# Transformer block: two attentions plus shared and top-4 routed experts

A Trainium2 kernel in Tile, and a series of changes to it. Each change is traced through the code, then its result is given.

The kernel normalises 1,024 token rows, then runs 64 attention units (two kinds, 16 heads, two batches) in one software-pipelined Python loop that loads, splits, projects, scores and evacuates different units in each iteration. Apart from the rank counts, matrix operands are split into fp16 high and low halves, and three matmuls per product accumulate in fp32 PSUM. A generator, background(), holds the norm transposes, the routing, the scatter, the shared expert and the 63 routed expert tiles; step() advances it between attention stages. Tiles share slots by tag in the pool wk, and dependencies follow the order in which the code reads and writes each tile, with manual dependencies from every scatter to the loads of scattered rows.

## The inputs

The reference program's inputs, by name, type and shape:

~~~text
L0_attn_x: float32 [2, 512, 256]
L0_attn_W_Q: float32 [16, 256, 128]
L0_attn_W_K: float32 [16, 256, 128]
L0_attn_W_V: float32 [16, 256, 128]
L0_attn_W_O: float32 [16, 128, 256]
L0_attn_b_Q: float32 [16, 128]
L0_attn_b_K: float32 [16, 128]
L0_attn_b_V: float32 [16, 128]
L0_attn_b_O: float32 [256]
L0_ffn_ln1_w: float32 [256]
L0_ffn_ln2_w: float32 [256]
L0_ffn_wq: float32 [256, 2048]
L0_ffn_wk: float32 [256, 512]
L0_ffn_wv: float32 [256, 512]
L0_ffn_wo: float32 [2048, 256]
L0_ffn_gate_w: float32 [32, 256]
L0_ffn_bias_e: float32 [32]
L0_ffn_weg: float32 [32, 256, 128]
L0_ffn_weu: float32 [32, 256, 128]
L0_ffn_wed: float32 [32, 128, 256]
L0_ffn_wsg: float32 [256, 128]
L0_ffn_wsu: float32 [256, 128]
L0_ffn_wsd: float32 [128, 256]
~~~

## The kernel

This version passes the check below.

~~~python
from contextlib import ExitStack
import concourse.bass as bass
import concourse.tile as tile
from concourse import mybir
from concourse.masks import make_identity
from concourse._compat import with_exitstack
F32 = mybir.dt.float32
F16 = mybir.dt.float16
I32 = mybir.dt.int32
U32 = mybir.dt.uint32
AF = mybir.ActivationFunctionType
ALU = mybir.AluOpType
AX = mybir.AxisListType
PSUM = bass.MemoryType.PSUM
DRAM = bass.MemoryType.DRAM
B, S, D = 2, 512, 256
NH, DH = 16, 128
NT = B * S // 128
NE, TOPK, DI = 32, 4, 128
NSLOT = 63
SW = 16.0
PSC = 64.0
CEXP = 1.0 / (SW * SW * DH ** 0.5)
BIG = 1.0e9 / CEXP
@with_exitstack
def block_kernel(ctx, tc, x_d, wa_d, wf_d, wall_d, wsh_d, rows_d, cols_d, gate_d, trig_d, tri_d, out_d):
    nc = tc.nc
    pe, act, dve, pool, sp = nc.tensor, nc.scalar, nc.vector, nc.gpsimd, nc.sync
    cst = ctx.enter_context(tc.tile_pool(name="cst", bufs=1))
    wk = ctx.enter_context(tc.tile_pool(name="wk", bufs=2))
    ps_s = ctx.enter_context(tc.tile_pool(name="ps_s", bufs=3, space=PSUM))
    ps_z = ctx.enter_context(tc.tile_pool(name="ps_z", bufs=2, space=PSUM))
    ps_m = ctx.enter_context(tc.tile_pool(name="ps_m", bufs=3, space=PSUM))
    dram = ctx.enter_context(tc.tile_pool(name="dram", bufs=1, space=DRAM))
    def mtile(name):
        return ps_m.tile([128, 512], F32, tag="m", name=name)
    def mm(out, l, r, first, last):
        pe.matmul(out, lhsT=l, rhs=r, start=first, stop=last)
    def mm3(out, pairs):
        n = len(pairs)
        for i, (lh, ll, rh, rl) in enumerate(pairs):
            mm(out, lh, rh, i == 0, False)
            mm(out, lh, rl, False, False)
            mm(out, ll, rh, False, i == n - 1)
    x_sb = cst.tile([128, NT, D], F32, name="x_sb")
    for h in range(2):
        sp.dma_start(out=x_sb[:, 4 * h:4 * h + 4, :], in_=x_d[512 * h:512 * h + 512, :].rearrange("(t p) d -> p t d", p=128))
    cols = cst.tile([128, 50], F32, name="cols")
    sp.dma_start(out=cols, in_=cols_d)
    rawkv, rawh = {}, {}
    def load_kv(g):
        rawkv[g] = wk.tile([128, 512], F32, tag="mxs", name=f"rawkv{g}", bufs=3)
        sp.dma_start(out=rawkv[g], in_=wf_d[g, :, 0:512])
    def load_head(kind, h):
        t = wk.tile([128, 1024], F32, tag="raw", name=f"raw{kind}{h}", bufs=4)
        if kind == "f":
            o = 512 + 512 * (h % 4)
            sp.dma_start(out=t, in_=wf_d[h // 4, :, o:o + 1024])
            rawh[kind, h] = t[:, 0:512]
            rawh[kind, h + 1] = t[:, 512:1024]
        else:
            sp.dma_start(out=t, in_=wa_d[h])
            rawh[kind, h] = t
    load_kv(0)
    load_head("f", 0)
    trig = wk.tile([128, 1024], F32, tag="trig", name="trig", bufs=1)
    sp.dma_start(out=trig, in_=trig_d)
    tri = cst.tile([128, 256], F32, name="tri")
    sp.dma_start(out=tri, in_=tri_d)
    rows = cst.tile([128, 2 * D + NE], F32, name="rows")
    sp.dma_start(out=rows, in_=rows_d)
    gate = cst.tile([128, 2, NE], F32, name="gate")
    sp.dma_start(out=gate, in_=gate_d)
    ident = cst.tile([128, 128], F32, name="ident")
    make_identity(nc, ident)
    mask = cst.tile([128, 512], F32, name="mask")
    pool.memset(mask, 0.0)
    dve.tensor_scalar(mask[:, 384:512], tri[:, 0:128], -BIG, None, ALU.mult)
    sutri = cst.tile([128, 128], F16, name="sutri")
    dve.tensor_copy(sutri, tri[:, 128:256])
    ones = cst.tile([128, 128], F16, name="ones")
    dve.memset(ones, 1.0)
    bqk = cst.tile([128, 32], F32, name="bqk")
    dve.tensor_scalar(bqk, cols[:, 0:32], SW, None, ALU.mult)
    bv = cst.tile([128, 16], F32, name="bv")
    dve.tensor_scalar(bv, cols[:, 32:48], PSC, None, ALU.mult)
    zer = cst.tile([128, NE], F32, name="zer")
    pool.memset(zer, 0.0)
    nhalf = cst.tile([128, 8], F32, name="nhalf")
    pool.memset(nhalf, -0.5)
    xg = dram.tile([NSLOT * 128, 2 * D], F16, name="xg")
    yg = dram.tile([NSLOT * 128, D], F32, name="yg")
    NPB = 3
    phl = [cst.tile([128, 2, 13, 128], F16, name=f"phl{i}") for i in range(NPB)]
    for t in phl:
        pool.memset(t[:, :, 1:3, :], 0.0)
        pool.memset(t[:, :, 5, :], 0.0)
    xn = cst.tile([128, NT, D], F32, name="xn")
    rms = wk.tile([128, NT, D], F32, tag="rows8", name="rms", bufs=1)
    xnT = cst.tile([128, 2, 2, B * S], F16, name="xnT")
    rT = cst.tile([128, 2, 2, B * S], F16, name="rT")
    acc = x_sb
    def ln_half(b):
        t4 = slice(4 * b, 4 * b + 4)
        st = wk.tile([128, 4, 6], F32, tag="st", name=f"st{b}")
        mv = wk.tile([128, 4, 2], F32, tag="mv", name=f"mv{b}")
        for t in range(4):
            dve.bn_stats(st[:, t, :], x_sb[:, 4 * b + t, :])
            dve.bn_aggr(mv[:, t, :], st[:, t, :])
        rs = wk.tile([128, 4], F32, tag="rs", name=f"rs{b}")
        dve.tensor_scalar(rs, mv[:, :, 1], 1e-5, None, ALU.add)
        pool.tensor_tensor(rs, rs, nhalf[:, 0:4], ALU.pow)
        ms = wk.tile([128, 4], F32, tag="ms", name=f"ms{b}")
        for t in range(4):
            dve.tensor_scalar(xn[:, 4 * b + t, :], x_sb[:, 4 * b + t, :], mv[:, t, 0:1], rs[:, t:t + 1], ALU.subtract, ALU.mult)
            sq = wk.tile([128, D], F32, tag="w2", name=f"sq{b}{t}", bufs=6)
            act.activation(sq, xn[:, 4 * b + t, :], AF.Square, accum_out=ms[:, t:t + 1])
        dve.tensor_scalar(ms, ms, 1.0 / D, 1e-6, ALU.mult, ALU.add)
        pool.tensor_tensor(ms, ms, nhalf[:, 0:4], ALU.pow)
        for t in range(4):
            dve.tensor_scalar(rms[:, 4 * b + t, :], xn[:, 4 * b + t, :], ms[:, t:t + 1], None, ALU.mult)
    def transpose_rows(dst, halves, t):
        sp.dma_start_transpose(dst.rearrange("p i k t -> p (i k) t")[:, :, 128 * t:128 * t + 128], halves.rearrange("p i d -> p (i d)"))
    def transpose_half(src, dst, b):
        for kt in range(2):
            p = mtile(f"tp{b}{kt}")
            for t in range(4):
                pe.transpose(p[:, 128 * t:128 * t + 128], src[:, 4 * b + t, 128 * kt:128 * kt + 128], ident)
            hi, lo = dst[:, 0, kt, 512 * b:512 * b + 512], dst[:, 1, kt, 512 * b:512 * b + 512]
            w = cols[:, 48 + kt:49 + kt]
            act.activation(hi, p, AF.Copy, scale=w)
            dve.scalar_tensor_tensor(lo, p, w, hi, ALU.mult, ALU.subtract)
    ln_half(0)
    transpose_half(rms, rT, 0)
    ln_half(1)
    transpose_half(rms, rT, 1)
    def split(raw, name, tag, n, bufs):
        t = wk.tile([128, 2, n], F16, tag=tag, name=name, bufs=bufs)
        dve.tensor_scalar(t[:, 0, :], raw, SW, None, ALU.mult)
        dve.scalar_tensor_tensor(t[:, 1, :], raw, SW, t[:, 0, :], ALU.mult, ALU.subtract)
        return t
    def scores(u, Q, K):
        sums = wk.tile([128, 8], F32, tag="sums", name=f"sums{u}", bufs=4)
        banks = [ps_s.tile([128, 512], F32, tag="s", name=f"s{u}_0"), None, None]
        P = [None] * 4
        def prod(qt, out):
            n = 128 * (qt + 1)
            q = slice(128 * qt, 128 * qt + 128)
            mm3(out, [(Q[:, 0, q], Q[:, 1, q], K[:, 0, 0:n], K[:, 1, 0:n])])
        def soft(qt, s):
            n = 128 * (qt + 1)
            p = wk.tile([128, n], F32, tag=f"p{qt}", name=f"p{u}_{qt}", bufs=2)
            dve.tensor_tensor_reduce(p[:, 0:n], s, mask[:, 512 - n:512], -CEXP, 3.0e38, ALU.add, ALU.min, sums[:, qt:qt + 1])
            act.activation(p[:, 0:n], p[:, 0:n], AF.Exp, bias=sums[:, qt:qt + 1], scale=-1.0, accum_out=sums[:, 4 + qt:5 + qt])
            P[qt] = p
        prod(3, banks[0])
        soft(3, banks[0])
        banks[1] = ps_s.tile([128, 512], F32, tag="s", name=f"s{u}_1")
        prod(2, banks[1][:, 0:384])
        prod(0, banks[1][:, 384:512])
        soft(2, banks[1][:, 0:384])
        soft(0, banks[1][:, 384:512])
        banks[2] = ps_s.tile([128, 512], F32, tag="s", name=f"s{u}_2")
        prod(1, banks[2][:, 0:256])
        soft(1, banks[2][:, 0:256])
        dve.reciprocal(sums[:, 4:8], sums[:, 4:8])
        hl = phl[u % NPB]
        for qt in (3, 2, 0, 1):
            n = 128 * (qt + 1)
            dve.tensor_scalar(P[qt], P[qt], sums[:, 4 + qt:5 + qt], PSC, ALU.mult, ALU.mult)
            hi, lo = (hl[:, i, 3 * qt:4 * qt + 1, :].rearrange("p k q -> p (k q)") for i in range(2))
            act.activation(hi, P[qt], AF.Copy)
            pool.tensor_tensor(lo, P[qt], hi, ALU.subtract)
        pt = wk.tile([128, 2, 13, 128], F16, tag="pt", name=f"pt{u}", bufs=2)
        sp.dma_start_transpose(pt.rearrange("p i j q -> p (i j) q"), hl.rearrange("p i j k -> p (i j k)"))
        return pt
    def values(u, pt, V, bias):
        z = ps_z.tile([128, 512], F32, tag="z", name=f"z{u}")
        for kt in range(4):
            o = z[:, 128 * kt:512].rearrange("p (a q) -> p a q", q=128)
            ph, pl = (pt[:, i, 4 * kt:10 + kt:3, :] for i in range(2))
            vh, vl = V[:, 0, kt, :], V[:, 1, kt, :]
            mm(o, vh, ph, kt == 0, False)
            mm(o, vh, pl, False, False)
            mm(o, vl, ph, False, kt == 3)
        zT = wk.tile([128, 2, 512], F16, tag="zT", name=f"zT{u}", bufs=10)
        if bias is None:
            act.activation(zT[:, 0, :], z, AF.Copy)
            dve.tensor_tensor(zT[:, 1, :], z, zT[:, 0, :], ALU.subtract)
        else:
            act.activation(zT[:, 0, :], z, AF.Identity, bias=bias)
            dve.scalar_tensor_tensor(zT[:, 1, :], z, bias, zT[:, 0, :], ALU.add, ALU.subtract)
        return zT
    def project_out(name, b, zs, Ws, dst):
        for pr in range(2):
            o = mtile(f"{name}_{pr}")
            for j in range(2):
                q = slice(128 * (2 * pr + j), 128 * (2 * pr + j) + 128)
                mm3(o[:, 256 * j:256 * j + 256],
                    [(z[:, 0, q], z[:, 1, q], W[:, 0, :], W[:, 1, :]) for z, W in zip(zs, Ws)])
            t = 4 * b + 2 * pr
            d = dst[:, t:t + 2, :].rearrange("p a d -> p (a d)")
            dve.scalar_tensor_tensor(d, o, 1.0 / (PSC * SW), d, ALU.mult, ALU.add)
    def proj_T(out, W, off, act_T, b):
        tk = slice(512 * b, 512 * b + 512)
        mm3(out, [(W[:, 0, off + 128 * kt:off + 128 * kt + 128], W[:, 1, off + 128 * kt:off + 128 * kt + 128],
                   act_T[:, 0, kt, tk], act_T[:, 1, kt, tk]) for kt in range(2)])
    def rope(name, ps, tag, bufs):
        t = wk.tile([128, 2, 512], F16, tag=tag, name=name, bufs=bufs)
        a = wk.tile([128, 512], F32, tag="w2", name=name + "a", bufs=6)
        c = wk.tile([128, 512], F32, tag="w2", name=name + "b", bufs=6)
        dve.tensor_tensor(a, ps, trig[:, 0:512], ALU.mult)
        act.activation(c[0:64, :], ps[64:128, :], AF.Copy)
        act.activation(c[64:128, :], ps[0:64, :], AF.Copy)
        dve.tensor_tensor(c, c, trig[:, 512:1024], ALU.mult)
        pool.tensor_tensor(a, a, c, ALU.add)
        act.activation(t[:, 0, :], a, AF.Copy)
        pool.tensor_tensor(t[:, 1, :], a, t[:, 0, :], ALU.subtract)
        return t
    class Unit:
        pass
    def split_kv(g):
        wkv[g] = split(rawkv.pop(g), f"wkv{g}", "mws", 512, 3)
    def split_head(kind, h):
        raw = rawh.pop((kind, h))
        n = 256 if kind == "f" else 768
        whq[kind, h] = split(raw[:, 0:n], f"wq{kind}{h}", "wqkv", n, 3)
        who[kind, h] = split(raw[:, n:n + 256], f"wo{kind}{h}", "wo", 256, 6)
    def proj_v(name, b, W, off, aT):
        ps = mtile(name)
        for kt in range(4):
            tk = slice(512 * b + 128 * kt, 512 * b + 128 * kt + 128)
            mm3(ps[:, 128 * kt:128 * kt + 128],
                [(aT[:, 0, d, tk], aT[:, 1, d, tk], W[:, 0, off + 128 * d:off + 128 * d + 128], W[:, 1, off + 128 * d:off + 128 * d + 128])
                 for d in range(2)])
        V = wk.tile([128, 2, 4, 128], F16, tag="V", name=name + "s", bufs=4)
        vf = V.rearrange("p a k e -> p a (k e)")
        act.activation(vf[:, 0, :], ps, AF.Copy, scale=1.0 / SW)
        dve.scalar_tensor_tensor(vf[:, 1, :], ps, 1.0 / SW, vf[:, 0, :], ALU.mult, ALU.subtract)
        return V
    def attn_qk(name, W, off, b, bias, tag, bufs):
        ps = mtile(name)
        proj_T(ps, W, off, xnT, b)
        t = wk.tile([128, 2, 512], F16, tag=tag, name=name + "s", bufs=bufs)
        act.activation(t[:, 0, :], ps, AF.Identity, bias=bias)
        dve.scalar_tensor_tensor(t[:, 1, :], ps, bias, t[:, 0, :], ALU.add, ALU.subtract)
        return t
    units = []
    for kind in ("f", "a"):
        for g in range(4):
            for hh in range(4):
                for b in range(B):
                    u = Unit()
                    u.kind, u.g, u.b, u.hh, u.h, u.i = kind, g, b, hh, 4 * g + hh, len(units)
                    units.append(u)
    wkv, whq, who = {}, {}, {}
    kvs = {}
    zts = {}
    def stage_load(u):
        if u.b == 0:
            if u.kind == "f":
                if u.hh == 0:
                    load_kv(u.g)
                if u.hh % 2 == 0:
                    load_head("f", u.h)
            else:
                load_head("a", u.h)
    def stage_split(u):
        if u.b == 0:
            if u.kind == "f" and u.hh == 0:
                split_kv(u.g)
            split_head(u.kind, u.h)
    def stage_proj(u):
        W = whq[u.kind, u.h]
        if u.kind == "f":
            if u.hh == 0:
                k_ps = mtile(f"fk{u.i}")
                proj_T(k_ps, wkv[u.g], 0, rT, u.b)
                K = rope(f"fK{u.i}", k_ps, "K", 4)
                kvs[u.g, u.b] = K, proj_v(f"fV{u.i}", u.b, wkv[u.g], 256, rT)
            u.K, u.V = kvs[u.g, u.b]
            q_ps = mtile(f"fq{u.i}")
            proj_T(q_ps, W, 0, rT, u.b)
            u.Q = rope(f"fQ{u.i}", q_ps, "Q", 3)
            u.bias = None
        else:
            h = u.h
            u.Q = attn_qk(f"aQ{u.i}", W, 0, u.b, bqk[:, h:h + 1], "Q", 3)
            u.K = attn_qk(f"aK{u.i}", W, 256, u.b, bqk[:, 16 + h:17 + h], "K", 4)
            u.V = proj_v(f"aV{u.i}", u.b, W, 512, xnT)
            u.bias = bv[:, h:h + 1]
    def stage_values(u):
        zts[u.kind, u.h, u.b] = values(u.i, u.P, u.V, u.bias)
    def stage_out(u):
        hs = range(4 * u.g, 4 * u.g + 4)
        project_out(f"o{u.i}", u.b, [zts[u.kind, h, u.b] for h in hs], [who[u.kind, h] for h in hs], xn if u.kind == "f" else acc)
    x2T = rT
    gateh = cst.tile([128, 2, 2 * NE], F16, name="gateh")
    iota = cst.tile([128, NE], F32, name="iota")
    slot = cst.tile([128, NT, TOPK], I32, name="slot")
    cw = cst.tile([128, NT, TOPK], F32, name="cw")
    widx = cst.tile([128, NSLOT], I32, name="widx")
    jota = cst.tile([128, NSLOT], F32, name="jota")
    pidx = cst.tile([128, 1], F32, name="pidx")
    ioi = cst.tile([128, NSLOT + 1], I32, name="ioi")
    pool.iota(ioi[:, 0:NSLOT], pattern=[[1, NSLOT]], base=0, channel_multiplier=0)
    pool.iota(ioi[:, NSLOT:NSLOT + 1], pattern=[[0, 1]], base=0, channel_multiplier=1)
    dve.tensor_copy(jota, ioi[:, 0:NSLOT])
    dve.tensor_copy(iota, ioi[:, 0:NE])
    dve.tensor_copy(pidx, ioi[:, NSLOT:NSLOT + 1])
    shW = []
    scatters = []
    def bc(ap, shape):
        return ap.to_broadcast(shape)
    def background():
        for t in range(NT):
            halves = wk.tile([128, 2, D], F16, tag="w2", name=f"xh{t}", bufs=6)
            act.activation(halves[:, 0, :], xn[:, t, :], AF.Copy)
            pool.tensor_tensor(halves[:, 1, :], xn[:, t, :], halves[:, 0, :], ALU.subtract)
            transpose_rows(xnT, halves, t)
            yield "norm"
        yield "wait"
        x2hl = wk.tile([128, NT, 2, D], F16, tag="rows8", name="x2hl", bufs=1)
        ms = cst.tile([128, NT], F32, name="ms2")
        for t in range(NT):
            sq = wk.tile([128, D], F32, tag="w2", name=f"sq2{t}", bufs=6)
            act.activation(sq, xn[:, t, :], AF.Square, accum_out=ms[:, t:t + 1])
        dve.tensor_scalar(ms, ms, 1.0 / D, 1e-6, ALU.mult, ALU.add)
        pool.tensor_tensor(ms, ms, nhalf, ALU.pow)
        gf = gate.rearrange("p k e -> p (k e)")
        dve.tensor_scalar(gateh[:, 0, :], gf, SW, None, ALU.mult)
        dve.scalar_tensor_tensor(gateh[:, 1, :], gf, SW, gateh[:, 0, :], ALU.mult, ALU.subtract)
        yield
        for t in range(NT):
            x2 = wk.tile([128, D], F32, tag="w2", name=f"x2{t}", bufs=6)
            dve.scalar_tensor_tensor(x2, xn[:, t, :], ms[:, t:t + 1], rows[:, D:2 * D], ALU.mult, ALU.mult)
            act.activation(x2hl[:, t, 0, :], x2, AF.Copy)
            pool.tensor_tensor(x2hl[:, t, 1, :], x2, x2hl[:, t, 0, :], ALU.subtract)
            transpose_rows(x2T, x2hl[:, t], t)
            if t % 2:
                yield
        lg = mtile("lg")
        for t in range(NT):
            tk = slice(128 * t, 128 * t + 128)
            mm3(lg[:, NE * t:NE * t + NE],
                [(x2T[:, 0, d, tk], x2T[:, 1, d, tk], gateh[:, 0, NE * d:NE * d + NE], gateh[:, 1, NE * d:NE * d + NE]) for d in range(2)])
        yield
        sh = [128, NT, NE]
        four = wk.tile([128, 4, NT, NE], F32, tag="trig", name="four", bufs=1)
        pr, sc, mk, rb = (four[:, i] for i in range(4))
        mx = cst.tile([128, NT], F32, name="mx")
        lg3 = lg[:, 0:NT * NE].rearrange("p (t e) -> p t e", e=NE)
        dve.tensor_reduce(mx, lg3, AX.X, ALU.max)
        dve.tensor_tensor(pr, lg3, bc(mx.unsqueeze(2), sh), ALU.subtract)
        act.activation(pr, pr, AF.Exp, scale=1.0 / SW)
        dve.tensor_reduce(mx, pr, AX.X, ALU.add)
        dve.reciprocal(mx, mx)
        dve.tensor_tensor(pr, pr, bc(mx.unsqueeze(2), sh), ALU.mult)
        dve.tensor_tensor(sc, pr, bc(rows[:, 2 * D:2 * D + NE].unsqueeze(1), sh), ALU.add)
        yield
        m8 = cst.tile([128, NT, 8], F32, name="m8")
        i8 = cst.tile([128, NT, 8], U32, name="i8")
        for t in range(NT):
            dve.max(m8[:, t, :], sc[:, t, :])
            dve.max_index(i8[:, t, :], m8[:, t, :], sc[:, t, :])
        idf = cst.tile([128, NT, TOPK], F32, name="idf")
        dve.tensor_copy(idf, i8[:, :, 0:TOPK])
        yield
        oh = wk.tile([128, NT, TOPK, NE], F32, tag="raw", name="oh", bufs=4)
        tmp = wk.tile([128, NT, TOPK, NE], F32, tag="raw", name="ohtmp", bufs=4)
        for k in range(TOPK):
            dve.tensor_tensor(oh[:, :, k, :], bc(iota.unsqueeze(1), sh), bc(idf[:, :, k:k + 1], sh), ALU.is_equal)
        dve.tensor_tensor(mk, oh[:, :, 0, :], oh[:, :, 1, :], ALU.add)
        dve.tensor_tensor(mk, mk, oh[:, :, 2, :], ALU.add)
        mk16 = cst.tile(sh, F16, name="mk16")
        dve.tensor_tensor(mk16, mk, oh[:, :, 3, :], ALU.add)
        cum16 = cst.tile([128, NT + 1, NE], F16, name="cum16")
        dve.memset(cum16[:, 0, :], 0.0)
        for t in range(NT):
            dve.tensor_tensor(cum16[:, t + 1, :], cum16[:, t, :], mk16[:, t, :], ALU.add)
        yield
        rk = mtile("rk")
        mm(rk[:, 0:NT * NE], sutri, mk16.rearrange("p t e -> p (t e)"), True, False)
        mm(rk[:, 0:NT * NE], ones, cum16[:, 0:NT, :].rearrange("p t e -> p (t e)"), False, True)
        mm(rk[:, NT * NE:NT * NE + NE], ones, cum16[:, NT, :], True, True)
        ci = cst.tile([128, NE], I32, name="ci")
        dve.tensor_scalar(ci, rk[:, NT * NE:NT * NE + NE], 127.0, None, ALU.add)
        ni = cst.tile([128, NE], I32, name="ni")
        dve.tensor_scalar(ni, ci, 7, None, ALU.arith_shift_right)
        nf = cst.tile([128, NE], F32, name="nf")
        dve.tensor_copy(nf, ni)
        cum = cst.tile([128, NE], F32, name="cumt")
        dve.tensor_tensor_scan(cum, nf, zer, 0.0, ALU.add, ALU.add)
        base = cst.tile([128, NE], F32, name="base")
        dve.tensor_tensor(base, cum, nf, ALU.subtract)
        dve.tensor_scalar(base, base, 128.0, None, ALU.mult)
        dve.tensor_tensor(rb, rk[:, 0:NT * NE].rearrange("p (t e) -> p t e", e=NE), bc(base.unsqueeze(1), sh), ALU.add)
        yield
        for k in range(TOPK):
            dve.tensor_tensor(tmp[:, :, k, :], oh[:, :, k, :], rb, ALU.mult)
        sl = cst.tile([128, NT, TOPK], F32, name="slf")
        dve.tensor_reduce(sl, tmp, AX.X, ALU.add)
        dve.tensor_copy(slot, sl)
        yield
        for t in range(NT):
            for k in range(TOPK):
                i = pool.indirect_dma_start(out=xg[:, :], out_offset=bass.IndirectOffsetOnAxis(ap=slot[:, t, k:k + 1], axis=0),
                                            in_=x2hl[:, t].rearrange("p i d -> p (i d)"), in_offset=None)
                scatters.append(i)
                tc.declare_no_dep(i.ins, group="scatter", reason="disjoint rows")
                tc.add_to_no_dep_group("scatter", i.ins)
            if t % 2:
                yield
        le = wk.tile([128, NSLOT, NE], F16, tag="raw", name="le", bufs=4)
        sj = [128, NSLOT, NE]
        dve.tensor_tensor(le, bc(cum.unsqueeze(1), sj), bc(jota.unsqueeze(2), sj), ALU.is_le)
        yield
        ej = cst.tile([128, NSLOT], F32, name="ej")
        dve.tensor_reduce(ej, le, AX.X, ALU.add)
        dve.tensor_scalar(ej, ej, NE - 1.0, 128.0, ALU.min, ALU.mult)
        dve.tensor_scalar(widx, ej, pidx, None, ALU.add)
        yield
        for k in range(TOPK):
            dve.tensor_tensor(tmp[:, :, k, :], oh[:, :, k, :], pr, ALU.mult)
        dve.tensor_reduce(cw, tmp, AX.X, ALU.add)
        dve.tensor_reduce(mx, cw, AX.X, ALU.add)
        dve.tensor_scalar(mx, mx, 1e-12, None, ALU.max)
        dve.reciprocal(mx, mx)
        dve.tensor_tensor(cw, cw, bc(mx.unsqueeze(2), [128, NT, TOPK]), ALU.mult)
        dve.tensor_scalar(cw, cw, 1.0 / SW, None, ALU.mult)
        yield
        af, xf = acc.rearrange("p t d -> p (t d)"), xn.rearrange("p t d -> p (t d)")
        for t in range(NT):
            dve.tensor_tensor(acc[:, t, :], acc[:, t, :], rows[:, 0:D], ALU.add)
        for i in range(4):
            c = slice(512 * i, 512 * i + 512)
            pool.tensor_tensor(af[:, c], af[:, c], xf[:, c], ALU.add)
        yield "acc"
        raws = wk.tile([128, 1024], F32, tag="raw", name="rawsh", bufs=4)
        sp.dma_start(out=raws[:, 0:768], in_=wsh_d)
        shW.append(split(raws[:, 0:768], "wshs", "mws", 768, 3))
        for b in range(B):
            yield from shared(b)
        yield "moe"
        pairs = [tuple(range(j, min(j + 2, NSLOT))) for j in range(0, NSLOT, 2)]
        loaded = 0
        for d, js in enumerate(pairs):
            while loaded < min(d + 2, len(pairs)):
                moe_load(pairs[loaded])
                loaded += 1
            yield from moe_tiles(js)
        yield "combine"
        for t in range(NT):
            for k in range(TOPK):
                yt = wk.tile([128, D], F32, tag="w2", name=f"yt{t}{k}", bufs=6)
                pool.indirect_dma_start(out=yt, out_offset=None, in_=yg[:, :],
                                        in_offset=bass.IndirectOffsetOnAxis(ap=slot[:, t, k:k + 1], axis=0))
                dve.scalar_tensor_tensor(acc[:, t, :], yt, cw[:, t, k:k + 1], acc[:, t, :], ALU.mult, ALU.add)
            yield
    def swiglu(name, g_ps, u_ps, n):
        th = wk.tile([128, 512], F32, tag="w2", name=name + "t", bufs=6)[:, 0:n]
        act.activation(th, g_ps, AF.Tanh, scale=0.5 / SW)
        dve.scalar_tensor_tensor(th, th, 1.0, g_ps, ALU.add, ALU.mult)
        dve.scalar_tensor_tensor(th, th, 0.5 / (SW * SW), u_ps, ALU.mult, ALU.mult)
        hs = wk.tile([128, 2, 512], F16, tag="w2", name=name + "s", bufs=6)
        act.activation(hs[:, 0, 0:n], th, AF.Copy)
        pool.tensor_tensor(hs[:, 1, 0:n], th, hs[:, 0, 0:n], ALU.subtract)
        return hs
    def shared(b):
        W = shW[0]
        tk = slice(512 * b, 512 * b + 512)
        ps = []
        for m in range(2):
            p = mtile(f"sh{b}{m}")
            mm3(p, [(W[:, 0, 256 * m + 128 * d:256 * m + 128 * d + 128], W[:, 1, 256 * m + 128 * d:256 * m + 128 * d + 128],
                     x2T[:, 0, d, tk], x2T[:, 1, d, tk]) for d in range(2)])
            ps.append(p)
        hs = swiglu(f"shs{b}", ps[0], ps[1], 512)
        yield
        for pr in range(2):
            o = mtile(f"sho{b}{pr}")
            for j in range(2):
                q = slice(128 * (2 * pr + j), 128 * (2 * pr + j) + 128)
                mm3(o[:, 256 * j:256 * j + 256], [(hs[:, 0, q], hs[:, 1, q], W[:, 0, 512:768], W[:, 1, 512:768])])
            t = 4 * b + 2 * pr
            d = acc[:, t:t + 2, :].rearrange("p a d -> p (a d)")
            dve.scalar_tensor_tensor(d, o, 1.0 / SW, d, ALU.mult, ALU.add)
        yield
    mraw = {}
    def moe_load(js):
        ws = []
        n = 128 * len(js)
        for j in js:
            w = wk.tile([128, 768], F32, tag="mw", name=f"mw{j}", bufs=3)
            pool.indirect_dma_start(out=w, out_offset=None, in_=wall_d,
                                    in_offset=bass.IndirectOffsetOnAxis(ap=widx[:, j:j + 1], axis=0))
            ws.append(w)
        xs = wk.tile([128, 4, 256], F16, tag="mxs", name=f"mxs{js[0]}", bufs=3)
        i = sp.dma_start_transpose(xs[:, :, 0:n], xg[128 * js[0]:128 * js[0] + n, :])
        for sc in scatters:
            tc.add_manual_dep(i.ins, sc.ins.name, mybir.DependencyInfo(mybir.DependencyClass.Sync, mybir.DependencyReason.DATA), reason="scattered rows")
        mraw[js[0]] = (ws, xs)
    def moe_tiles(js):
        n = 128 * len(js)
        ws, xs = mraw.pop(js[0])
        xs = xs.rearrange("p (i k) t -> p i k t", i=2)
        Ws = []
        for j, w in zip(js, ws):
            t = wk.tile([128, 2, 768], F16, tag="mws", name=f"mws{j}", bufs=3)
            pool.tensor_scalar(t[:, 0, :], w, SW, 1.0, ALU.mult, ALU.mult)
            dve.scalar_tensor_tensor(t[:, 1, :], w, SW, t[:, 0, :], ALU.mult, ALU.subtract)
            Ws.append(t)
        gu = mtile(f"mgu{js[0]}")
        for i, W in enumerate(Ws):
            for m in range(2):
                c = slice(128 * i, 128 * i + 128)
                mm3(gu[:, 256 * m + 128 * i:256 * m + 128 * i + 128],
                    [(W[:, 0, 256 * m + 128 * d:256 * m + 128 * d + 128], W[:, 1, 256 * m + 128 * d:256 * m + 128 * d + 128],
                      xs[:, 0, d, c], xs[:, 1, d, c]) for d in range(2)])
        hs = swiglu(f"mh{js[0]}", gu[:, 0:n], gu[:, 256:256 + n], n)
        yield
        y = mtile(f"my{js[0]}")
        for i in range(len(js)):
            c = slice(128 * i, 128 * i + 128)
            mm3(y[:, 256 * i:256 * i + 256], [(hs[:, 0, c], hs[:, 1, c], Ws[i][:, 0, 512:768], Ws[i][:, 1, 512:768])])
        ys = wk.tile([128, 512], F32, tag="w2", name=f"mys{js[0]}", bufs=6)
        act.activation(ys[:, 0:2 * n], y[:, 0:2 * n], AF.Copy)
        j0 = js[0]
        sp.dma_start(out=yg[128 * j0:128 * j0 + n, :].rearrange("(i p) d -> p i d", p=128), in_=ys[:, 0:2 * n].rearrange("p (i d) -> p i d", d=256))
        yield
    zr = wk.tile([128, 1024], F32, tag="raw", name="zr", bufs=4)
    pool.memset(zr, 0.0)
    zh = zr.bitcast(F16)
    for i in range(16):
        n = NSLOT * 128 // 16
        sp.dma_start(out=xg[n * i:n * i + n, :].rearrange("(p r) d -> p (r d)", p=126), in_=zh[0:126, :])
    N = len(units)
    NF = 32
    LAG = 2
    bg = background()
    state = [""]
    def step(n, until=None):
        for _ in range(n):
            if state[0] in ("done", until):
                return
            state[0] = next(bg, "done") or ""
    split_kv(0)
    split_head("f", 0)
    stage_proj(units[0])
    stage_load(units[4])
    for i in range(N + LAG):
        if i < N:
            u = units[i]
            u.P = scores(u.i, u.Q, u.K)
        if i + 6 < N:
            stage_load(units[i + 6])
        if i + 2 < N:
            stage_split(units[i + 2])
        if i + 1 < N:
            stage_proj(units[i + 1])
        if i >= LAG:
            v = units[i - LAG]
            stage_values(v)
            if v.hh == 3:
                if v.kind == "a" and v.g == 3:
                    step(1000)
                stage_out(v)
        if 1 <= i <= 5:
            step(2, "wait")
        if i == NF + LAG - 1:
            step(1)
        if i >= NF + LAG - 1:
            step(4)
    step(1000)
    for t in range(NT):
        sp.dma_start(out=out_d[128 * t:128 * t + 128, :], in_=acc[:, t, :])
def _layout(i):
    import numpy as np
    def c(a):
        return np.ascontiguousarray(a)
    f = {k.replace("L0_", ""): np.asarray(v) for k, v in i.items()}
    heads = [f[k].reshape(16, 2, 128, 128).transpose(0, 2, 1, 3).reshape(16, 128, 256) for k in ("attn_W_Q", "attn_W_K", "attn_W_V")]
    wa = c(np.concatenate(heads + [f["attn_W_O"]], axis=2))
    perm = np.concatenate([np.arange(0, 128, 2), np.arange(1, 128, 2)])
    wq = f["ffn_wq"].reshape(2, 128, 4, 4, 128)[..., perm].transpose(2, 1, 3, 0, 4).reshape(4, 128, 4, 256)
    wk = f["ffn_wk"].reshape(2, 128, 4, 128)[..., perm].transpose(2, 1, 0, 3).reshape(4, 128, 256)
    wv = f["ffn_wv"].reshape(2, 128, 4, 128).transpose(2, 1, 0, 3).reshape(4, 128, 256)
    fo = f["ffn_wo"].reshape(4, 4, 128, 256).transpose(0, 2, 1, 3)
    wf = c(np.concatenate([wk, wv, np.concatenate([wq, fo], axis=3).reshape(4, 128, 2048)], axis=2))
    eg = f["ffn_weg"].reshape(32, 2, 128, 128).transpose(0, 2, 1, 3).reshape(32, 128, 256)
    eu = f["ffn_weu"].reshape(32, 2, 128, 128).transpose(0, 2, 1, 3).reshape(32, 128, 256)
    wall = c(np.concatenate([eg, eu, f["ffn_wed"]], axis=2).reshape(32 * 128, 768))
    sg = f["ffn_wsg"].reshape(2, 128, 128).transpose(1, 0, 2).reshape(128, 256)
    su = f["ffn_wsu"].reshape(2, 128, 128).transpose(1, 0, 2).reshape(128, 256)
    wsh = c(np.concatenate([sg, su, f["ffn_wsd"]], axis=1))
    rows = c(np.broadcast_to(np.concatenate([f["attn_b_O"], f["ffn_ln2_w"], f["ffn_bias_e"]]), (128, 544)))
    cols = c(np.concatenate([f["attn_b_Q"].T, f["attn_b_K"].T, f["attn_b_V"].T, f["ffn_ln1_w"].reshape(2, 128).T], axis=1))
    gate = c(f["ffn_gate_w"].reshape(32, 2, 128).transpose(2, 1, 0))
    inv = (np.float32(1.0) / np.float32(10000.0) ** (np.arange(0, 128, 2, dtype=np.float32) / np.float32(128))).astype(np.float32)
    ang = (np.arange(512, dtype=np.float32)[None, :] * inv[:, None]).astype(np.float32).astype(np.float64)
    cos, sin = np.cos(ang).astype(np.float32), np.sin(ang).astype(np.float32)
    trig = c(np.concatenate([np.concatenate([cos, cos], axis=0), np.concatenate([-sin, sin], axis=0)], axis=1))
    p = np.arange(128)
    tri = c(np.concatenate([p[None, :] > p[:, None], p[:, None] < p[None, :]], axis=1).astype(np.float32))
    return [c(f["attn_x"].reshape(1024, 256)), wa, wf, wall, wsh, rows, cols, gate, trig, tri]
def kernel(**inputs):
    import concourse.bacc as _bacc
    from concourse.bass_utils import run_bass_kernel_spmd as _run
    nc = _bacc.Bacc("TRN2", target_bir_lowering=False, num_devices=1)
    arrays, args = {}, []
    for n, a in enumerate(_layout(inputs)):
        arrays[f"in_{n}_dram"] = a
        args.append(nc.dram_tensor(f"in_{n}_dram", a.shape, mybir.dt.from_np(a.dtype), kind="ExternalInput").ap())
    args.append(nc.dram_tensor("out_0_dram", (B * S, D), F32, kind="ExternalOutput").ap())
    with tile.TileContext(nc) as tc:
        block_kernel(tc, *args)
    r = _run(nc, [arrays], core_ids=[0])
    return r.results[0]["out_0_dram"].reshape(B, S, D)
~~~

## The check

Each version is built for the chip and then run in the instruction-level simulator with its race detector on. The run must end, and the outputs must be finite and agree with the reference within bounds. A version can fail by a data race (a PSUM bank conflict among them), a semaphore race, a deadlock, NaN or inf, wrong values, a read of memory that it has not written, or a refusal by the build. The simulator fills memory that was never written with NaN and refuses most reads of bytes that still belong to an earlier tile. Tile gives a tile its slot at its first write; tiles of one tag take their slots in the order in which the code first writes them, while other ready work may be reordered; a deadlock over slots is found when the kernel is built.

## Change 1, to the kernel above

~~~diff
--- before.py
+++ after.py
@@ -378,7 +378,7 @@
         dve.memset(cum16[:, 0, :], 0.0)
         for t in range(NT):
             dve.tensor_tensor(cum16[:, t + 1, :], cum16[:, t, :], mk16[:, t, :], ALU.add)
-        yield
+        yield 2.0
         rk = mtile("rk")
         mm(rk[:, 0:NT * NE], sutri, mk16.rearrange("p t e -> p (t e)"), True, False)
         mm(rk[:, 0:NT * NE], ones, cum16[:, 0:NT, :].rearrange("p t e -> p (t e)"), False, True)
@@ -395,13 +395,13 @@
         dve.tensor_tensor(base, cum, nf, ALU.subtract)
         dve.tensor_scalar(base, base, 128.0, None, ALU.mult)
         dve.tensor_tensor(rb, rk[:, 0:NT * NE].rearrange("p (t e) -> p t e", e=NE), bc(base.unsqueeze(1), sh), ALU.add)
-        yield
+        yield 2.0
         for k in range(TOPK):
             dve.tensor_tensor(tmp[:, :, k, :], oh[:, :, k, :], rb, ALU.mult)
         sl = cst.tile([128, NT, TOPK], F32, name="slf")
         dve.tensor_reduce(sl, tmp, AX.X, ALU.add)
         dve.tensor_copy(slot, sl)
-        yield
+        yield 2.0
         for t in range(NT):
             for k in range(TOPK):
                 i = pool.indirect_dma_start(out=xg[:, :], out_offset=bass.IndirectOffsetOnAxis(ap=slot[:, t, k:k + 1], axis=0),
@@ -409,8 +409,7 @@
                 scatters.append(i)
                 tc.declare_no_dep(i.ins, group="scatter", reason="disjoint rows")
                 tc.add_to_no_dep_group("scatter", i.ins)
-            if t % 2:
-                yield
+                yield 1.0
         le = wk.tile([128, NSLOT, NE], F16, tag="raw", name="le", bufs=4)
         sj = [128, NSLOT, NE]
         dve.tensor_tensor(le, bc(cum.unsqueeze(1), sj), bc(jota.unsqueeze(2), sj), ALU.is_le)
~~~

The change makes three bare yields in background() return 2.0 and replaces the yield after every second t of the scatter loop with a yield 1.0 after each indirect DMA. Two things are to be checked: whether the four raw slots still serve oh, ohtmp, le and the load_head tiles in their new first-write order without a circular wait, and whether step() treats the numbers as ordinary stops.

Head h of kind "a" fills a raw tile at i = 26 + 2h and `split_head` frees it at i = 30 + 2h. Four steps an iteration put the first write of oh at i = 34 and of ohtmp at i = 35, beside heads 3 and 4. The 32 scatter steps then run from i = 35 to i = 43, and oh and ohtmp are last read in the cw step at i = 44.

Heads 5 to 8, loaded at i = 36, 38, 40 and 42, take the slots of heads 3 to 6, whose splits stand in those same iterations and read no waiting tile. At i = 43 le meets oh, ohtmp, head 7 and head 8. Head 7's split and the cw step need neither le nor head 9, so both can go ahead; le takes one freed slot, head 9 another, and rawsh, also at i = 44, the third. No circle closes.

`state[0] = next(bg, "done") or ""` stores 2.0 or 1.0, and `state[0] in ("done", until)` sees until as None there. The numbers match nothing, so each is an ordinary stop, and the longer generator reaches its last yield at i = 63, before `step(1000)` at i = 64.

Verdict: it passes the check.

Result: the version passed the check.

## Change 2, to the kernel above

~~~diff
--- before.py
+++ after.py
@@ -565,8 +565,8 @@
                 if v.kind == "a" and v.g == 3:
                     step(1000)
                 stage_out(v)
-        if 1 <= i <= 5:
-            step(2, "wait")
+        if i >= 3:
+            step(1, "wait")
         if i == NF + LAG - 1:
             step(1)
         if i >= NF + LAG - 1:
~~~

The change replaces two background steps per iteration for i from 1 to 5 with one step per iteration from i = 3 onward, still bounded by "wait". Two things are to be checked: whether every norm step reads its xn rows before stage_out adds the feed-forward result to them, and whether the steps this call takes after "wait" has been passed leave the later background order valid.

Norm step t copies `xn[:, t, :]` into halves and transposes it into xnT. One step per iteration from i = 3 puts t = 5 at i = 8, t = 6 at i = 9 and t = 7 at i = 10. `stage_out(v)` runs for units[6] (b = 0) at i = 8 and for units[7] (b = 1) at i = 9, above the step call. Through project_out it adds the first head group's output into `xn[:, 0:4, :]`, then `xn[:, 4:8, :]`. Steps 0 to 5 read their rows before that; steps 6 and 7 read theirs after it. Dependencies follow code order, so xnT columns 768 to 1023 receive the changed rows.

The generator reaches "wait" at i = 11, and the call then returns at once until `step(1)` at i = 33. From i = 34 it adds a fifth step per iteration, but one generator keeps its own order, and units[31] has already been through stage_out.

In kind "a", attn_qk and proj_v read xnT. Batch 1, positions 256 to 511, gets queries, keys and values from the wrong input: ordered accesses, wrong numbers.

Verdict: it gives wrong values.

Result: the version gave wrong values.

~~~text
output 0 (2, 512, 256): relative error 3.909e-01 (under 2e-2 is asked for); farthest at (1, 489, 128): -68.25794982910156 for 34.517086029052734
~~~

## Change 3, to the kernel above

~~~diff
--- before.py
+++ after.py
@@ -113,7 +113,7 @@
         ms = wk.tile([128, 4], F32, tag="ms", name=f"ms{b}")
         for t in range(4):
             dve.tensor_scalar(xn[:, 4 * b + t, :], x_sb[:, 4 * b + t, :], mv[:, t, 0:1], rs[:, t:t + 1], ALU.subtract, ALU.mult)
-            sq = wk.tile([128, D], F32, tag="w2", name=f"sq{b}{t}", bufs=6)
+            sq = wk.tile([128, D], F32, tag="w2", name=f"sq{b}{t}", bufs=5)
             act.activation(sq, xn[:, 4 * b + t, :], AF.Square, accum_out=ms[:, t:t + 1])
         dve.tensor_scalar(ms, ms, 1.0 / D, 1e-6, ALU.mult, ALU.add)
         pool.tensor_tensor(ms, ms, nhalf[:, 0:4], ALU.pow)
@@ -171,7 +171,7 @@
             hi, lo = (hl[:, i, 3 * qt:4 * qt + 1, :].rearrange("p k q -> p (k q)") for i in range(2))
             act.activation(hi, P[qt], AF.Copy)
             pool.tensor_tensor(lo, P[qt], hi, ALU.subtract)
-        pt = wk.tile([128, 2, 13, 128], F16, tag="pt", name=f"pt{u}", bufs=2)
+        pt = wk.tile([128, 2, 13, 128], F16, tag="pt", name=f"pt{u}", bufs=3)
         sp.dma_start_transpose(pt.rearrange("p i j q -> p (i j) q"), hl.rearrange("p i j k -> p (i j k)"))
         return pt
     def values(u, pt, V, bias):
~~~

The change asks for five buffers instead of six at the sq tile of ln_half, under tag w2, and three instead of two for pt in scores. Two things are to be checked: whether tag w2 has one valid slot count when its other sites still say bufs=6, and whether a third pt slot of 6,656 bytes per partition fits in SBUF beside everything else.

`ln_half(0)` is the first code to ask for tag w2, and its sq tiles now ask with bufs=5. Eight sq tiles, four per half, do so. transpose_half, split_kv and split_head use other tags. Next comes `stage_proj(units[0])`, where units[0] has kind "f" and hh = 0, so it calls rope for K. There `a = wk.tile([128, 512], F32, tag="w2", name=name + "a", bufs=6)` asks the same pool for the same tag with six. A tag owns one set of slots in its pool, so five and six cannot both hold, and the build stops at this tile() call.

The pt tile is 2 × 13 × 128 × 2 = 6,656 bytes per partition. cst takes 62.6 KiB and wk 144.5 KiB, together 207 of the 208 KiB that the Trainium skill's page "SBUF — State Buffer" leaves usable. Dropping a 2,048-byte w2 slot does not make room, so the third pt slot is a second fault. scores is first called after `stage_proj(units[0])`, so the tag conflict is met first.

Verdict: the build refuses it.

Result: the version was refused by the build.

~~~text
AssertionError: In a pool, same tags must have the same bufs, align_bytes and offset, but bufs 6 != 5 or align_bytes 32 != 32 or offset None != None for w2
  line 616, in kernel: block_kernel(tc, *args)
  line 549, in block_kernel: stage_proj(units[0])
  line 279, in stage_proj: K = rope(f"fK{u.i}", k_ps, "K", 4)
  line 210, in rope: a = wk.tile([128, 512], F32, tag="w2", name=name + "a", bufs=6)
~~~
